# A change to a kernel

A Trainium2 kernel in raw Bass. Each change is traced through the code before it is run; then its result is given, and at the end why.

## The inputs

From the reference program:

~~~python
kernel_name = 'mk_xattn_ffn_d2_seqx_r4_07a3d7'
~~~

The reference program's inputs, by name, type and shape:

~~~text
x: float32 [4, 1024, 256]
ctx_1024: float32 [4, 154, 256]
mask_BxSxS2_ik1: int32 [4, 1024, 154]
mask_Bx1xSxS2_ff0: float32 [4, 1, 1024, 154]
L0_xattn_w_q: float32 [256, 256]
L0_xattn_b_q: float32 [256]
L0_xattn_w_k: float32 [256, 256]
L0_xattn_b_k: float32 [256]
L0_xattn_w_v: float32 [256, 256]
L0_xattn_b_v: float32 [256]
L0_xattn_w_o: float32 [256, 256]
L0_xattn_b_o: float32 [256]
L0_ffn_Wg: float32 [8, 256]
L0_ffn_W1: float32 [8, 512, 256]
L0_ffn_W2: float32 [8, 512, 256]
L0_ffn_W3: float32 [8, 256, 512]
L1_xattn_wo_w: float32 [256, 256]
L1_xattn_wo_b: float32 [256]
L1_ffn_w_gate: float32 [704, 256]
L1_ffn_w_up: float32 [704, 256]
L1_ffn_w_down: float32 [256, 704]
~~~

## The kernel

This version passes the check below. Parts that the changes do not touch are left out, as marked.

~~~python
from contextlib import ExitStack, contextmanager
import numpy as np
import concourse.bass as bass
from concourse import mybir
F32, F32R, BF16, I32, U32 = (mybir.dt.float32, mybir.dt.float32r, mybir.dt.bfloat16, mybir.dt.int32,
                             mybir.dt.uint32)
ALU = mybir.AluOpType
ACT = mybir.ActivationFunctionType
AX = mybir.AxisListType
P = 128
LOG_P = 7
B, S, D = 4, 1024, 256
# ... lines 13 to 15 left out
NT = TOK // P
BLK = 512
NB = TOK // BLK
TPB = BLK // P
KC = D // P
# ... lines 21 to 33 left out
def layer_norm(nc, sb, sem, stats, tag):
    total, gap, spread = sb("ln_total", [P, NT]), sb("ln_gap", [P, NT]), sb("ln_spread", [P, NT])
    var, sd, inv = sb("ln_var", [P, NT]), sb("ln_sd", [P, NT]), sb("ln_inv", [P, NT])
# ... lines 37 to 39 left out
    def vector(e):
# ... lines 41 to 62 left out
        e.scalar_tensor_tensor(out=shift[:], in0=total[:], scalar=-0.5, in1=rstd[:], op0=ALU.mult,
                               op1=ALU.mult).then_inc(norm_ready, 1)
# ... lines 65 to 76 left out
    def sem(name):
        used.append(nc.alloc_semaphore(name=prefix + name))
        return used[-1]
# ... lines 80 to 82 left out
def constants(nc, ident, ident_b):
    with ExitStack() as ctx:
        sem = ctx.enter_context(stage_semaphores(nc, "id_"))
        zeroed, drawn = sem("zeroed"), sem("drawn")
        block = ctx.enter_context(nc.Block())
        @block.gpsimd
        def _(e):
            e.memset(ident[:], 0.0).then_inc(zeroed, 1)
            e.wait_ge(zeroed, 1)
            e.affine_select(out=ident[:], in_=ident[:], compare_op=ALU.not_equal, fill=1.0, base=0,
                            pattern=[[-1, P]], channel_multiplier=1).then_inc(drawn, 1)
            e.wait_ge(drawn, 1)
            e.tensor_copy(ident_b[:], ident[:]).then_inc(drawn, 1)
def prepare_keys(nc, X, stats, x, ctxT, wkT, bk, wvT, bv, key_parts, v_dram):
    with ExitStack() as ctx:
        def sb(name, shape, dt=F32):
            return ctx.enter_context(nc.sbuf_tensor("pk_" + name, shape, dt))
        sem = ctx.enter_context(stage_semaphores(nc, "pk_"))
# ... lines 101 to 113 left out
        block = ctx.enter_context(nc.Block())
        @block.sync
        def _(e):
            e.dma_start(cT[:], ctxT.rearrange("(c p) t -> p c t", p=P)).then_inc(w_loaded, 16)
            e.dma_start(wk[:], wkT.rearrange("(c p) t -> p c t", p=P)).then_inc(w_loaded, 16)
            e.dma_start(wv[:], wvT.rearrange("(c p) t -> p c t", p=P)).then_inc(w_loaded, 16)
            e.dma_start(bks[:], bk).then_inc(w_loaded, 16)
            e.dma_start(bvs[:], bv.partition_broadcast(P)).then_inc(w_loaded, 16)
            for q in range(4):
                e.dma_start(X[:, q * 8:q * 8 + 8, :], x[q * 8:q * 8 + 8].rearrange("n p d -> p n d")
                            ).then_inc(x_loaded[q], 16)
            for l, steps in ((1, 4), (0, 8)):
                e.wait_ge(cut, steps)
                for i in range(3):
                    e.dma_start(key_parts[l, i].rearrange("(c p) t -> p c t", p=P), parts[l][:, i, :, :]
                                ).then_inc(stored, 16)
            e.wait_ge(v_taken, 2 * B)
            for b in range(B):
                e.dma_start(v_dram[b, 0:KM, :], vm[:, b, :]).then_inc(stored, 16)
                e.dma_start(v_dram[b, KM:SK, :], vr[:, b, :]).then_inc(stored, 16)
            e.wait_ge(stored, 16 * (6 + 2 * B))
        @block.tensor
        def _(e):
            e.wait_ge(w_loaded, 80)
            for m in range(KC):
                for a in range(2):
                    for c in range(KC):
                        mm = e.matmul(ps[:, 2 * m + a, 0:half], wk[:, c, m * P:(m + 1) * P],
                                      cT[:, c, a * half:(a + 1) * half], start=(c == 0), stop=(c == KC - 1))
                    mm.then_inc(k_ready, 1)
            for b in range(B):
                if b >= 2:
                    e.wait_ge(v_taken, 2 * (b - 1))
                for r, (lo, n) in enumerate(((0, KM), (KM, KR))):
                    for c in range(KC):
                        mm = e.matmul(ps[0:n, 4 + 2 * (b % 2) + r, 0:D], cT[:, c, b * SK + lo:b * SK + lo + n],
                                      wv[:, c, :], start=(c == 0), stop=(c == KC - 1))
                    mm.then_inc(v_ready, 1)
        @block.vector
        def _(e):
            e.wait_ge(w_loaded, 80)
            def split(src, p, n):
                e.tensor_copy(p[:, 0], src).then_inc(cut, 1)
                e.wait_ge(cut, n + 1)
                e.tensor_tensor(rest[:], src, p[:, 0], ALU.subtract).then_inc(cut, 1)
# ... lines 159 to 161 left out
                e.tensor_tensor(p[:, 2], rest[:], p[:, 1], ALU.subtract).then_inc(cut, 1)
                e.wait_ge(cut, n + 4)
            def quarter_stats(q):
                e.wait_ge(x_loaded[q], 16)
                with e.Fori(0, NT // 16) as i:
                    for t in range(4):
                        tile_stats(e, X, stats, q * (NT // 4) + 4 * i + t).then_inc(x_stats, 1)
            split(cT[:], parts[1], 0)
            quarter_stats(0)
            for m in range(KC):
                for a in range(2):
                    e.wait_ge(k_ready, 2 * m + a + 1)
                    e.tensor_scalar(kf[:, m, a * half:(a + 1) * half], ps[:, 2 * m + a, 0:half],
                                    bks[:, m:m + 1], DK ** -0.5, ALU.add, ALU.mult).then_inc(k_taken, 1)
# ... lines 176 to 186 left out
def prepare_queries(nc, X, stats, ident, query_parts, wqT=None, bq=None):
    tag = "q0_" if wqT is not None else "q1_"
    with ExitStack() as ctx:
        def sb(name, shape, dt=F32):
            return ctx.enter_context(nc.sbuf_tensor(tag + name, shape, dt))
        sem = ctx.enter_context(stage_semaphores(nc, tag))
        project = wqT is not None
        rstd, shift, norm_ready, ln_vector, ln_scalar = layer_norm(nc, sb, sem, stats, "")
# ... lines 195 to 197 left out
        tp = ctx.enter_context(nc.psum_tensor(tag + "tp", [P, 2, KC, BLK], F32))
        qp = ctx.enter_context(nc.psum_tensor(tag + "qp", [P, 2, KC, BLK], F32))
        src = qp if project else tp
        w_loaded, zero_bias = sem("w_loaded"), sem("zero_bias")
        xn_ready, tp_ready, xnT_ready, qp_ready = (sem(s) for s in ("xn_ready", "tp_ready", "xnT_ready", "qp_ready"))
# ... lines 203 to 205 left out
        block = ctx.enter_context(nc.Block())
        @block.sync
        def _(e):
            if project:
                e.dma_start(wq[:], wqT.rearrange("(c p) t -> p c t", p=P)).then_inc(w_loaded, 16)
                e.dma_start(bqs[:], bq).then_inc(w_loaded, 16)
            with e.Fori(0, NB // 2) as i:
                for k in range(2):
                    e.wait_ge(part2, 2 * i + k + 1)
                    for c in range(3):
                        e.dma_start(query_parts[c].rearrange("(m p) t -> p m t", p=P)[
                            :, :, bass.ts(2 * i + k, BLK)], parts[:, k, c, :, :]).then_inc(stored[k], 16)
            for k in range(2):
                e.wait_ge(stored[k], 48 * (NB // 2))
        @block.scalar
        def _(e):
# ... lines 222 to 224 left out
            def normalise(i, k):
                for t in range(TPB):
                    e.activation(xn[:, k, t, :], X[:, (2 * i + k) * TPB + t, :], ACT.Identity,
                                 bias=shift[:, bass.ds((2 * i + k) * TPB + t, 1)],
                                 scale=rstd[:, bass.ds((2 * i + k) * TPB + t, 1)]).then_inc(xn_ready, 1)
            with e.Fori(0, NB // 2) as i:
                for k in range(2):
                    e.wait_ge(tp_ready, 2 * i)
# ... lines 233 to 242 left out
        def _(e):
            if project:
                e.wait_ge(w_loaded, 32)
            with e.Fori(0, NB // 2) as i:
                for k in range(2):
# ... lines 248 to 253 left out
                    mm.then_inc(tp_ready, 1)
# ... lines 255 to 264 left out
        def _(e):
# ... lines 266 to 271 left out
            with e.Fori(0, NB // 2) as i:
                if project:
                    for k in range(2):
                        e.wait_ge(tp_ready, 2 * i + k + 1)
# ... lines 276 to 288 left out
def attention(nc, tag, X, stats, ident, ident_b, query_parts, key_parts, v_dram, mask, maskT, woT, bo, exact_mask, relu):
    MDT = F32R if exact_mask else BF16
    NMP = 2 if exact_mask else 1
    with ExitStack() as ctx:
        def sb(name, shape, dt=F32):
            return ctx.enter_context(nc.sbuf_tensor(tag + name, shape, dt))
        def pb(name, shape, dt=F32):
            return ctx.enter_context(nc.psum_tensor(tag + name, shape, dt))
        sem = ctx.enter_context(stage_semaphores(nc, tag))
# ... lines 298 to 347 left out
        block = ctx.enter_context(nc.Block())
# ... lines 349 to 408 left out
        def _(e):
# ... lines 410 to 421 left out
            e.tensor_copy(identm[:], ident[:]).then_inc(spread_set, 1)
            for j in range(4):
                e.tensor_copy(spread_f[0:32, 32 * j:32 * j + KR], ident[0:32, 0:KR]).then_inc(spread_set, 1)
            e.wait_ge(spread_set, 5)
            e.tensor_copy(spread[:], spread_f[:]).then_inc(spread_set, 1)
            def convert1(n, b, k):
# ... lines 428 to 432 left out
                e.tensor_scalar(M1[:, k], raw1[:, k], 0.0, NEG, ALU.is_equal, ALU.mult).then_inc(mask1_ready, 1)
            def convert2(n, b, k):
# ... lines 435 to 438 left out
                for m, (raw, out) in enumerate(pairs):
# ... lines 440 to 444 left out
                    else:
                        e.tensor_scalar(out[:, 0], raw, 0.0, NEG, ALU.is_equal, ALU.mult).then_inc(mask2_ready, 1)
# ... lines 447 to 473 left out
        def _(e):
# ... lines 475 to 527 left out
            def out(n, k, t, step, turned):
                T = TPB * n + t
# ... lines 530 to 553 left out
            def body(b, first, last):
                for k in range(2):
# ... lines 556 to 563 left out
                    for u in range(NU2):
# ... lines 565 to 574 left out
                        t, step = out_step(u)
# ... lines 576 to 583 left out
        def _(e):
# ... lines 585 to 600 left out
            def body(b, first, last):
                for k in range(2):
                    n = 2 * b + k
                    ahead, behind = not (last and k == 1), not (first and k == 0)
                    for u in range(NU2):
# ... lines 606 to 612 left out
                        t, step = out_step(u)
# ... lines 614 to 622 left out
        def _(e):
# ... lines 624 to 636 left out
            def cut_max(n, b, k):
# ... lines 638 to 642 left out
                e.tensor_scalar(p[0], rmax[:, k], -1.0, None, ALU.mult).then_inc(nparts_step, 1)
                e.wait_ge(nparts_step, 5 * n + 1)
                e.scalar_tensor_tensor(out=r[0], in0=rmax[:, k], scalar=-1.0, in1=p[0], op0=ALU.mult,
                                       op1=ALU.subtract).then_inc(nparts_step, 1)
# ... lines 647 to 649 left out
                e.tensor_tensor(r[1], r[0], p[1], ALU.subtract).then_inc(nparts_step, 1)
                e.wait_ge(nparts_step, 5 * n + 4)
                e.tensor_copy(p[2], r[1]).then_inc(nparts_step, 1)
            def normalise(T):
# ... lines 654 to 657 left out
                e.reciprocal(rsum[:], y[:, :, DK]).then_inc(rsum_ready, 1)
# ... lines 659 to 661 left out
                e.tensor_tensor(cn[:].rearrange("p (h d) -> p h d", h=H), y[:, :, 0:DK],
                                rsum[:].unsqueeze(2).to_broadcast([P, H, DK]), ALU.mult).then_inc(cn_ready, 1)
            def residual(T):
# ... lines 665 to 667 left out
                e.tensor_tensor(o[:], Y1[:, D:2 * D], bos[:], ALU.add).then_inc(o_taken, 1)
                e.wait_ge(o_taken, T + 1)
                e.scalar_tensor_tensor(out=X[:, T, :], in0=o[:], scalar=0.0, in1=X[:, T, :],
                                       op0=ALU.max if relu else ALU.add, op1=ALU.add).then_inc(x_ready, 1)
                e.wait_ge(x_ready, T + 1)
                tile_stats(e, X, stats, T).then_inc(x_stats, 1)
# ... lines 674 to 685 left out
            def body(b, first, last):
                if not first:
                    copy_keys(b)
                for k in range(2):
                    n = 2 * b + k
                    ahead, behind = not (last and k == 1), not (first and k == 0)
                    for u in range(NU2):
# ... lines 693 to 696 left out
                                cut_max(n + 1, b + k, 1 - k)
                        t, step = out_step(u)
                        if behind and step == 0:
                            normalise(TPB * (n - 1) + t)
                        if behind and step == 2:
                            residual(TPB * (n - 1) + t)
            batches(e, body)
            for t in range(TPB):
# ... lines 705 to 716 stand in the diff
        W3 = outer.enter_context(nc.sbuf_tensor("m_W3", [P, NE, FC, D], F32))
        best = outer.enter_context(nc.sbuf_tensor("m_best", [P, NT, 8], F32))
        best_i = outer.enter_context(nc.sbuf_tensor("m_best_i", [P, NT, 8], U32))
        row_of = outer.enter_context(nc.sbuf_tensor("m_row_of", [P, MB], U32))
        gate_of = outer.enter_context(nc.sbuf_tensor("m_gate_of", [P, MB], F32))
        expert_of = outer.enter_context(nc.sbuf_tensor("m_expert_of", [P, MB], I32))
# ... lines 723 to 729 stand in the diff
            return ctx.enter_context(nc.sbuf_tensor("r_" + name, shape, dt))
        sem = ctx.enter_context(stage_semaphores(nc, "r_"))
        rstd, shift, norm_ready, ln_vector, ln_scalar = layer_norm(nc, sb, sem, stats, "")
        xn, xnT, wg = sb("xn", [P, 2, TPB, D]), sb("xnT", [P, 2, KC, BLK]), sb("wg", [P, KC, NE])
        top, top_i = sb("top", [P, 2, TPB, 8]), sb("top_i", [P, 2, TPB, 8], U32)
        zero = sb("zero", [P, D])
        tp = ctx.enter_context(nc.psum_tensor("r_tp", [P, 2, KC, BLK], F32))
# ... lines 737 to 740 left out
        xn_ready, tp_ready, xnT_ready, lg_ready, best_ready, index_ready = (
            sem(s) for s in ("xn_ready", "tp_ready", "xnT_ready", "lg_ready", "best_ready", "index_ready"))
        acc_v = acc_dram[0:TOK].rearrange("(t p) d -> p t d", p=P)
        xn_v = xn_dram[0:TOK].rearrange("(t p) d -> p t d", p=P)
        block = ctx.enter_context(nc.Block())
        @block.sync
        def _(e):
            e.dma_start(wg[:], wgT.rearrange("(c p) t -> p c t", p=P)).then_inc(wg_loaded, 16)
            e.dma_start(acc_v, X[:]).then_inc(stored, 16)
            e.wait_ge(zeroed, 1)
            e.dma_start(acc_dram[TOK:TOK + P, :], zero[:]).then_inc(stored, 16)
            e.dma_start(xn_dram[TOK:TOK + P, :], zero[:]).then_inc(stored, 16)
            with e.Fori(0, NB // 2) as i:
                for k in range(2):
                    e.wait_ge(xn_ready, TPB * (2 * i + k + 1))
                    e.dma_start(xn_v[:, bass.ts(2 * i + k, TPB), :], xn[:, k]).then_inc(xn_stored[k], 16)
                    x = 2 * i + k
                    e.dma_start(W1[:, x], w1T[x].rearrange("(c p) f -> p c f", p=P)).then_inc(w_loaded, 16)
                    e.dma_start(W2[:, x], w2T[x].rearrange("(c p) f -> p c f", p=P)).then_inc(w_loaded, 16)
                    e.dma_start(W3[:, x], w3T[x].rearrange("(c p) f -> p c f", p=P)).then_inc(w_loaded, 16)
            e.wait_ge(stored, 48)
            for k in range(2):
                e.wait_ge(xn_stored[k], 16 * (NB // 2))
            e.wait_ge(w_loaded, 48 * NE)
        @block.scalar
        def _(e):
            ln_scalar(e)
            e.wait_ge(norm_ready, 1)
            with e.Fori(0, NB // 2) as i:
                for k in range(2):
                    e.wait_ge(tp_ready, 2 * i)
                    e.wait_ge(xn_stored[k], 16 * i)
                    for t in range(TPB):
                        T = (2 * i + k) * TPB + t
                        e.activation(xn[:, k, t, :], X[:, T, :], ACT.Identity, bias=shift[:, bass.ds(T, 1)],
                                     scale=rstd[:, bass.ds(T, 1)]).then_inc(xn_ready, 1)
        @block.tensor
        def _(e):
            e.wait_ge(wg_loaded, 16)
            with e.Fori(0, NB // 2) as i:
                for k in range(2):
# ... lines 782 to 787 left out
                    mm.then_inc(tp_ready, 1)
# ... lines 789 to 798 left out
        def _(e):
            e.memset(zero[:], 0.0).then_inc(zeroed, 1)
            ln_vector(e)
            with e.Fori(0, NB // 2) as i:
                for k in range(2):
                    e.wait_ge(tp_ready, 2 * i + k + 1)
# ... lines 805 to 807 left out
                for k in range(2):
# ... lines 809 to 818 left out
                    e.tensor_copy(best[:, bass.ts(n, TPB), :], top[:, k]).then_inc(kept, 1)
                    e.tensor_copy(best_i[:, bass.ts(n, TPB), :], top_i[:, k]).then_inc(kept, 1)
            e.wait_ge(kept, 2 * NB)
def sort_pairs(nc, ident, best, best_i, row_of, gate_of, expert_of):
    with ExitStack() as ctx:
        def sb(name, shape, dt=F32):
            return ctx.enter_context(nc.sbuf_tensor("s_" + name, shape, dt))
        sem = ctx.enter_context(stage_semaphores(nc, "s_"))
        count_i, count = sb("count_i", [P, P], I32), sb("count", [P, P])
        token_i, token1 = sb("token_i", [P, NT], I32), sb("token1", [P, NT])
        empty_i, empty = sb("empty_i", [P, 1], I32), sb("empty", [P, 1])
        before, ones = sb("before", [P, P], BF16), sb("ones", [P, P], BF16)
# ... lines 831 to 851 left out
        step, hot_ready, hot_used = sem("step"), sem("hot_ready"), sem("hot_used")
        block = ctx.enter_context(nc.Block())
        @block.gpsimd
        def _(e):
            e.iota(count_i[:], pattern=[[1, P]], base=0, channel_multiplier=0).then_inc(drawn, 1)
            e.iota(token_i[:], pattern=[[P, NT]], base=1, channel_multiplier=1).then_inc(drawn, 1)
            e.iota(empty_i[:], pattern=[[0, 1]], base=TOK, channel_multiplier=1).then_inc(drawn, 1)
            e.memset(before_f[:], 0.0).then_inc(drawn, 1)
            e.memset(ones[:], 1.0).then_inc(const_ready, 1)
            e.memset(zeros[:], 0.0).then_inc(const_ready, 1)
            e.memset(ones_f[:], 1.0).then_inc(const_ready, 1)
            e.wait_ge(drawn, 4)
            e.affine_select(out=before_f[:], in_=before_f[:], compare_op=ALU.is_ge, fill=1.0, base=0,
                            pattern=[[-1, P]], channel_multiplier=1).then_inc(drawn, 1)
            e.wait_ge(drawn, 5)
            e.tensor_copy(before[:], before_f[:]).then_inc(const_ready, 1)
            e.tensor_copy(count[:], count_i[:]).then_inc(const_ready, 1)
            e.tensor_copy(token1[:], token_i[:]).then_inc(const_ready, 1)
            e.tensor_copy(empty[:], empty_i[:]).then_inc(const_ready, 1)
        @block.scalar
        def _(e):
            e.wait_ge(diff_ready, 1)
            e.activation(ediff[:], diff[:], ACT.Exp).then_inc(ediff_ready, 1)
        @block.tensor
        def _(e):
            e.wait_ge(const_ready, 7)
            e.wait_ge(both_ready, 1)
            m = both[:].rearrange("p t e -> p (t e)")
            e.matmul(ps[:, 0, 0:NT * NE], before[:], m, start=True, stop=True)
            e.matmul(ps[:, 1, 0:NT * NE], ones[:], m, start=True, stop=True).then_inc(counts_ready, 1)
            e.matmul(ps[:, 2, 0:P], zeros[:], zeros[:], start=True, stop=False, skip_group_check=True)
            e.matmul(ps[:, 2, P:2 * MB], zeros[:], zeros[:, 0:2 * MB - P], start=False, stop=False,
                     skip_group_check=True)
            with e.Fori(0, NT // 2) as i:
                for k in range(2):
                    e.wait_ge(hot_ready, 3 * TOP * (2 * i + k + 1))
                    for c in range(TOP):
                        mm = e.matmul(ps[:, 2, 0:2 * MB], who[:, k, c, :],
                                      what[:, k, c].rearrange("p a b -> p (a b)"), start=False, stop=False,
                                      skip_group_check=True)
                    mm.then_inc(hot_used, 1)
        @block.vector
        def _(e):
            steps = [0]
            def chain(ins):
                steps[0] += 1
                ins.then_inc(step, 1)
                e.wait_ge(step, steps[0])
            e.tensor_tensor(diff[:], best[:, :, 1], best[:, :, 0], ALU.subtract).then_inc(diff_ready, 1)
# ... lines 901 to 905 left out
            e.tensor_tensor(both[:], one_hot[:, 0], one_hot[:, 1], ALU.add).then_inc(both_ready, 1)
# ... lines 907 to 933 left out
            chain(e.tensor_tensor(passed[:], b_end[:].unsqueeze(1).to_broadcast([P, MB, NE]),
                                  count[:, 0:MB].unsqueeze(2).to_broadcast([P, MB, NE]), ALU.is_le))
            chain(e.tensor_reduce(passed_n[:], passed[:], AX.X, ALU.add))
            chain(e.tensor_scalar(expert_of[:], passed_n[:], float(NE - 1), None, ALU.min))
            with e.Fori(0, NT // 2) as i:
                for k in range(2):
                    T = 2 * i + k
                    e.wait_ge(hot_used, 2 * i)
                    for c in range(TOP):
                        no = block_no[:, c, bass.ds(T, 1)]
                        e.tensor_scalar(who[:, k, c, :], count[:], in_block[:, c, bass.ds(T, 1)], None,
                                        ALU.is_equal).then_inc(hot_ready, 1)
                        e.tensor_scalar(what[:, k, c, 0], count[:, 0:MB], no, token1[:, bass.ds(T, 1)],
                                        ALU.is_equal, ALU.mult).then_inc(hot_ready, 1)
                        e.tensor_scalar(what[:, k, c, 1], count[:, 0:MB], no, gate[:, c, bass.ds(T, 1)],
                                        ALU.is_equal, ALU.mult).then_inc(hot_ready, 1)
            e.wait_ge(hot_used, NT)
            chain(e.tensor_copy(gate_of[:], ps[:, 2, MB:2 * MB]))
            chain(e.tensor_scalar(filled[:], ps[:, 2, 0:MB], 0.0, None, ALU.is_equal))
            chain(e.tensor_scalar(row_f[:], filled[:], empty[:, 0:1], -1.0, ALU.mult, ALU.add))
# ... lines 954 to 960 stand in the diff
        def pb(name, shape):
            return ctx.enter_context(nc.psum_tensor("e_" + name, shape, F32))
        sem = ctx.enter_context(stage_semaphores(nc, "e_"))
        row_in, row_out = sb("row_in", [P, 2, 1], U32), sb("row_out", [P, 2, 1], U32)
        xg, xgT = sb("xg", [P, 2, D]), sb("xgT", [P, 2, KC, P])
        act, hid, hidT = sb("act", [P, 2, FE]), sb("hid", [P, 2, FE]), sb("hidT", [P, 2, FC, P])
        y = sb("y", [P, 2, D])
        xt = pb("xt", [P, BLK])
        h1, h2 = pb("h1", [P, 2, BLK]), pb("h2", [P, 2, BLK])
        ht, yp = pb("ht", [P, BLK]), pb("yp", [P, BLK])
        gathered = [sem(f"gathered{k}") for k in range(2)]
        in_ready, out_ready, xt_ready, xgT_ready, h_ready, act_ready, hid_ready, ht_ready, hidT_ready, yp_ready, \
            y_ready, added, x_stats = (sem(s) for s in (
# ... lines 974 to 979 stand in the diff
                    body(e, j, j % 2, j // 2)
                with e.Fori(1, (MB - 4) // 2) as i:
                    body(e, 2 * i + 1, 1, i)
                    body(e, 2 * i + 2, 0, i + 1)
                for j in range(MB - 3, MB):
                    body(e, j, j % 2, j // 2)
            return run
        def is_first(j):
            return isinstance(j, int) and j == 0
        def there(j, ahead):
            return not (isinstance(j, int) and j + ahead >= MB)
        def late(j, n):
            return not (isinstance(j, int) and j < n)
        block = ctx.enter_context(nc.Block())
        @block.gpsimd
        def _(e):
            def gather(j, k):
# ... lines 997 to 999 left out
                e.indirect_dma_start(out=xg[:, k, :], out_offset=None, in_=xn_dram,
                                     in_offset=bass.IndirectOffsetOnAxis(ap=row_in[:, k, :], axis=0)
                                     ).then_inc(gathered[k], 16)
            def add(j, k):
# ... lines 1004 to 1007 left out
                e.indirect_dma_start(out=acc_dram, out_offset=bass.IndirectOffsetOnAxis(ap=row_out[:, k, :], axis=0),
                                     in_=y[:, k, :], in_offset=None, compute_op=ALU.add).then_inc(added, 16)
            def body(e, j, k, nth):
                if there(j, 2):
                    gather(j + 2, k)
                if not is_first(j):
                    add(j - 1, 1 - k)
            gather(0, 0)
            gather(1, 1)
            blocks(body)(e)
            add(MB - 1, 1)
# ... lines 1019 to 1024 stand in the diff
                            acc_dram[0:TOK].rearrange("(q t p) d -> q p t d", q=4, p=P)[q]).then_inc(loaded[q], 16)
        @block.tensor
        def _(e):
            def turn_x(j, k, nth):
                e.wait_ge(gathered[k], 16 * (nth + 1))
                if late(j, 1):
                    e.wait_ge(xgT_ready, j)
                for c in range(KC):
                    mm = e.transpose(xt[:, c * P:(c + 1) * P], xg[:, k, c * P:(c + 1) * P], ident[:])
                mm.then_inc(xt_ready, 1)
            def hidden(j, k):
                x = e.value_load(expert_of[0:1, bass.ds(j, 1)], min_val=0, max_val=NE - 1)
# ... lines 1037 to 1039 left out
                for h, W in ((h1, W1), (h2, W2)):
                    for c in range(KC):
                        mm = e.matmul(h[:, k, :], xgT[:, k, c, :],
                                      W[:, bass.ds(x, 1), c, :].rearrange("p e f -> p (e f)"), start=(c == 0),
# ... lines 1044 to 1073 left out
        def _(e):
            def context(j, k):
                e.wait_ge(xt_ready, j + 1)
                if late(j, 2):
                    e.wait_ge(h_ready, 2 * (j - 1))
                e.activation(xgT[:, k].rearrange("p c t -> p (c t)"), xt[:, 0:D], ACT.Copy).then_inc(xgT_ready, 1)
            def body(e, j, k, nth):
                e.wait_ge(h_ready, 2 * j + 1)
                if late(j, 2):
                    e.wait_ge(hid_ready, j - 1)
                e.activation(act[:, k, :], h1[:, k, :], ACT.Silu).then_inc(act_ready, 1)
                if there(j, 1):
                    context(j + 1, 1 - k)
                e.wait_ge(ht_ready, j + 1)
                if late(j, 2):
                    e.wait_ge(yp_ready, j - 1)
                e.activation(hidT[:, k].rearrange("p c t -> p (c t)"), ht[:], ACT.Copy).then_inc(hidT_ready, 1)
            context(0, 0)
            blocks(body)(e)
        @block.vector
        def _(e):
            def row_for_gather(j, k, nth):
                if late(j, 2):
                    e.wait_ge(gathered[k], 16 * nth)
                e.tensor_copy(row_in[:, k, :], row_of[:, bass.ds(j, 1)]).then_inc(in_ready, 1)
            def out(j, k):
                if late(j, 2):
                    e.wait_ge(added, 16 * (j - 1))
                e.tensor_copy(row_out[:, k, :], row_of[:, bass.ds(j, 1)]).then_inc(out_ready, 1)
# ... lines 1103 to 1108 stand in the diff
                e.wait_ge(act_ready, j + 1)
                e.wait_ge(h_ready, 2 * j + 2)
                if late(j, 2):
                    e.wait_ge(ht_ready, j - 1)
# ... lines 1113 to 1118 stand in the diff
            out(MB - 1, 1)
            for q in range(4):
                e.wait_ge(loaded[q], 16)
                with e.Fori(0, NT // 16) as i:
# ... lines 1123 to 1169 stand in the diff
                n = P if f < FIC - 1 else LAST
# ... lines 1171 to 1211 stand in the diff
        @block.scalar
        def _(e):
            for i, (_, m, n, out) in enumerate(jobs):
# ... lines 1215 to 1221 stand in the diff
        def pb(name, shape):
# ... lines 1223 to 1229 stand in the diff
        q_h = [quantiser(sb, f"qh{k}", FI) for k in range(2)]
        xq, xqT = sb("xq", [P, 2, D]), sb("xqT", [P, 2, KC, P])
        act, hid, hq, hqT = sb("act", [P, 2, FI]), sb("hid", [P, FI]), sb("hq", [P, 2, FI]), sb("hqT", [P, 2, FIC, P])
        o = sb("o", [P, 2, D])
        gate, up = pb("gate", [P, 2, BLK]), pb("up", [P, 2, BLK])
        xt, ht, yp = pb("xt", [P, BLK]), pb("ht", [P, 2, BLK]), pb("yp", [P, BLK])
        xn_ready, x_measured, x_step, xq_ready, xt_ready, xqT_ready, x_chain = (sem(s) for s in (
            "xn_ready", "x_measured", "x_step", "xq_ready", "xt_ready", "xqT_ready", "x_chain"))
        gu_ready, act_ready, hid_ready, h_chain, h_rounded, hq_ready, ht_ready, hqT_ready = (sem(s) for s in (
            "gu_ready", "act_ready", "hid_ready", "h_chain", "h_rounded", "hq_ready", "ht_ready", "hqT_ready"))
        yp_ready, o_ready = sem("yp_ready"), sem("o_ready")
        stored = [sem(f"stored{k}") for k in range(2)]
        def late(t, n):
            return not (isinstance(t, int) and t < n)
        def steps(body):
# ... lines 1245 to 1255 left out
        block = ctx.enter_context(nc.Block())
        @block.scalar
        def _(e):
            ln_scalar(e)
            e.wait_ge(norm_ready, 1)
            def normalise(t, k):
                if late(t, 2):
                    e.wait_ge(x_measured, t - 1)
                e.activation(xn[:, k, :], X[:, t, :], ACT.Identity, bias=shift[:, bass.ds(t, 1)],
                             scale=rstd[:, bass.ds(t, 1)]).then_inc(xn_ready, 1)
            def x_T(t, k):
                e.wait_ge(xt_ready, t + 1)
                if late(t, 2):
                    e.wait_ge(gu_ready, 2 * (t - 1))
                e.activation(xqT[:, k].rearrange("p c t -> p (c t)"), xt[:, 0:D], ACT.Copy).then_inc(xqT_ready, 1)
            def silu(t, k):
                e.wait_ge(gu_ready, 2 * t + 1)
# ... lines 1273 to 1276 left out
            def h_T(t, k):
# ... lines 1278 to 1283 left out
                e.activation(hqT[0:LAST, k, 5, :], ht[0:LAST, 1, P:2 * P], ACT.Copy).then_inc(hqT_ready, 1)
# ... lines 1285 to 1299 left out
        def _(e):
            ln_vector(e)
            def measure_x(t, k):
# ... lines 1303 to 1305 left out
                count = [6 * t]
                def chain(ins):
                    count[0] = count[0] + 1
                    ins.then_inc(x_chain, 1)
                    e.wait_ge(x_chain, count[0])
                fp4_measure(e, q_x[k], xn[:, k, :], chain).then_inc(x_measured, 1)
            def hidden(t, k):
                e.wait_ge(act_ready, t + 1)
                e.wait_ge(gu_ready, 2 * t + 2)
                if late(t, 1):
                    e.wait_ge(h_rounded, t)
                e.tensor_tensor(hid[:].rearrange("p (a f) -> p a f", a=2), up[:, :, 0:HALF],
                                act[:, k, :].rearrange("p (a f) -> p a f", a=2), ALU.mult).then_inc(hid_ready, 1)
# ... lines 1319 to 1321 left out
                count = [8 * t]
                def chain(ins):
                    count[0] = count[0] + 1
                    ins.then_inc(h_chain, 1)
                    e.wait_ge(h_chain, count[0])
                chain(fp4_measure(e, q_h[k], hid[:], chain))
                fp4_round(e, q_h[k], chain).then_inc(h_rounded, 1)
            def residual(t, k, half):
# ... lines 1330 to 1332 left out
                e.tensor_tensor(o[:, k, :], yp[:, 0:D], X[:, t, :], ALU.add).then_inc(o_ready, 1)
# ... lines 1334 to 1344 left out
        def _(e):
            def finish_x(t, k):
                e.wait_ge(x_measured, t + 1)
                if late(t, 2):
                    e.wait_ge(xt_ready, t - 1)
                count = [2 * t]
                def chain(ins):
                    count[0] = count[0] + 1
                    ins.then_inc(x_step, 1)
                    e.wait_ge(x_step, count[0])
                chain(fp4_round(e, q_x[k], chain))
                fp4_rescale(e, q_x[k], xq[:, k, :]).then_inc(xq_ready, 1)
            def finish_hidden(t, k):
                e.wait_ge(h_rounded, t + 1)
                if late(t, 2):
                    e.wait_ge(ht_ready, t - 1)
                fp4_rescale(e, q_h[k], hq[:, k, :]).then_inc(hq_ready, 1)
            def body(e, t, k, half):
                if there(t, 2):
                    finish_x(t + 2, k)
                if there(t, 0):
                    finish_hidden(t, k)
            finish_x(0, 0)
            finish_x(1, 1)
            steps(body)(e)
        @block.tensor
        def _(e):
# ... lines 1372 to 1378 left out
            def gate_up(t, k):
                e.wait_ge(xqT_ready, t + 1)
                for s, (ps, read) in enumerate(((gate, act_ready), (up, hid_ready))):
# ... lines 1382 to 1388 left out
                    mm.then_inc(gu_ready, 1)
# ... lines 1390 to 1417 left out
            steps(body)(e)
        @block.sync
        def _(e):
            def body(e, t, k, half):
                if there(t, -2):
                    e.wait_ge(o_ready, t - 1)
                    e.dma_start(y[t - 2], o[:, k, :]).then_inc(stored[k], 16)
            steps(body)(e)
            for k in range(2):
                e.wait_ge(stored[k], 16 * (NT // 2))
def xattn_ffn_kernel(nc, a, out):
    with ExitStack() as ctx:
        X = ctx.enter_context(nc.sbuf_tensor("X", [P, NT, D], F32))
        stats = ctx.enter_context(nc.sbuf_tensor("stats", [P, NT, 6], F32))
        ident = ctx.enter_context(nc.sbuf_tensor("ident", [P, P], F32))
        ident_b = ctx.enter_context(nc.sbuf_tensor("ident_b", [P, P], BF16))
        def dram(name, shape, dt=F32):
            return nc.dram_tensor(name, shape, dt, kind="Internal").ap()
        key_parts = dram("key_parts", (2, 3, D, CTX), BF16)
# ... lines 1437 to 1442 stand in the diff
        prepare_queries(nc, X, stats, ident, query_parts, a["wqT"], a["bq"])
# ... lines 1444 to 1450 stand in the diff
                      a["mask1"].rearrange("b o (t p) s -> (b o t) p s", p=P),
# ... lines 1452 to 1458 stand in the diff
                def _(e):
                    e.dma_start(y.rearrange("n p d -> p n d"), X[:]).then_inc(dbg, 16)
                    e.wait_ge(dbg, 16)
STAGES = 4
def kernel(**inputs):
    import numpy as _np
    import concourse.bacc as _bacc
# ... lines 1466 to 1469 left out
    laid = {
# ... lines 1471 to 1476 left out
        "wgT": arr("L0_ffn_Wg").T, "w1T": arr("L0_ffn_W1").transpose(0, 2, 1),
        "w2T": arr("L0_ffn_W2").transpose(0, 2, 1), "w3T": arr("L0_ffn_W3").transpose(0, 2, 1),
# ... lines 1479 to 1491 left out
~~~

## The check

Each version is built for the chip and then run in the instruction-level simulator with its race detector on. The run must end, and the outputs must be finite and agree with the reference within bounds. A version can fail by a data race, a semaphore race, a deadlock, NaN or inf, wrong values, a read of memory that it has not written, or a refusal by the build. The simulator fills memory that was never written with NaN and refuses most reads of bytes that still belong to an earlier tile.

## Change 1, to the kernel above

~~~diff
--- before.py
+++ after.py
@@ -705,12 +705,56 @@
                 normalise(TPB * (NB - 1) + t)
                 residual(TPB * (NB - 1) + t)
             e.wait_ge(x_stats, NT)
+FI = 704
+FIC = -(-FI // P)
+LAST = FI - (FIC - 1) * P
+HALF = FI // 2
+QB = 16
+ROUND = 1.5 * 2.0 ** 22
+TIE_DOWN = 1.0 - 2.0 ** -22
+EXPONENT = 0x7F800000
+def quantiser(sb, name, width):
+    blocks = [sb(f"{name}_{s}", [P, width // QB]) for s in ("amax", "scale", "inv")]
+    return (*blocks, sb(f"{name}_v", [P, width]), sb(f"{name}_m", [P, width]))
+def by_block(ap):
+    return ap.rearrange("p (b q) -> p b q", q=QB)
+def over_block(q, ap):
+    return ap.unsqueeze(2).to_broadcast([P, q[0].shape[1], QB])
+def fp4_measure(e, q, src, chain):
+    amax, scale, inv, v, m = q
+    chain(e.tensor_reduce(amax[:], by_block(src), AX.X, ALU.max, apply_absolute_value=True))
+    chain(e.tensor_scalar(scale[:], amax[:], 1.0 / 6.0, 1e-12, ALU.mult, ALU.max))
+    chain(e.reciprocal(inv[:], scale[:]))
+    chain(e.tensor_scalar(inv[:], inv[:], TIE_DOWN, None, ALU.mult))
+    chain(e.tensor_tensor(by_block(v[:]), by_block(src), over_block(q, inv[:]), ALU.mult))
+    chain(e.tensor_scalar(m[:].bitcast(I32), v[:].bitcast(I32), EXPONENT, None, ALU.bitwise_and))
+    return e.tensor_scalar(m[:], m[:], 1.0, ROUND, ALU.max, ALU.mult)
+def fp4_round(e, q, chain):
+    v, m = q[3:]
+    chain(e.tensor_tensor(v[:], v[:], m[:], ALU.add))
+    return e.tensor_tensor(v[:], v[:], m[:], ALU.subtract)
+def fp4_rescale(e, q, out):
+    return e.tensor_tensor(by_block(out), by_block(q[3][:]), over_block(q, q[1][:]), ALU.mult)
+GU, DN = 2 * FIC * D, KC * FI
+def fp4_weights(fw):
+    return (fw[:, 0:GU].rearrange("p (a d) -> p a d", d=D),
+            fw[:, GU:GU + DN].rearrange("p (a f) -> p a f", f=FI))
+def load_fp4_weights(e, fw, w_gate, w_up, w_down, loaded):
+    gu, dn = fp4_weights(fw)
+    for s, w in enumerate((w_gate, w_up)):
+        e.dma_start(gu[:, s * FIC:s * FIC + FIC - 1, :],
+                    w[0:(FIC - 1) * P, :].rearrange("(f p) d -> p f d", p=P)).then_inc(loaded, 16)
+        e.dma_start(gu[0:LAST, s * FIC + FIC - 1, :], w[(FIC - 1) * P:FI, :]).then_inc(loaded, 16)
+    for c in range(KC):
+        e.dma_start(dn[:, c, :], w_down[c * P:(c + 1) * P, :]).then_inc(loaded, 16)
 NE, FE = 8, 512
 FC = FE // P
 TOP = 2
 MB = (TOP * TOK + NE * (P - 1)) // P + 1
 assert MB % 2 == 0
-def mixture_of_experts(nc, X, stats, ident, xn_dram, acc_dram, wgT, w1T, w2T, w3T):
+WSHARE = -(-(GU + DN) // (MB // 2 - 3) // QB) * QB
+FW = WSHARE * (MB // 2 - 3)
+def mixture_of_experts(nc, X, stats, ident, xn_dram, acc_dram, wgT, w1T, w2T, w3T, fw, w_gate, w_up, w_down):
     with ExitStack() as outer:
         W1 = outer.enter_context(nc.sbuf_tensor("m_W1", [P, NE, KC, FE], F32))
         W2 = outer.enter_context(nc.sbuf_tensor("m_W2", [P, NE, KC, FE], F32))
@@ -723,7 +767,8 @@
         w_loaded = outer.enter_context(nc.semaphore("m_w_loaded"))
         route(nc, X, stats, ident, xn_dram, acc_dram, wgT, w1T, w2T, w3T, W1, W2, W3, best, best_i, w_loaded)
         sort_pairs(nc, ident, best, best_i, row_of, gate_of, expert_of)
-        experts(nc, X, stats, ident, xn_dram, acc_dram, W1, W2, W3, row_of, gate_of, expert_of)
+        experts(nc, X, stats, ident, xn_dram, acc_dram, W1, W2, W3, row_of, gate_of, expert_of, fw,
+                w_gate, w_up, w_down)
 def route(nc, X, stats, ident, xn_dram, acc_dram, wgT, w1T, w2T, w3T, W1, W2, W3, best, best_i, w_loaded):
     with ExitStack() as ctx:
         def sb(name, shape, dt=F32):
@@ -954,7 +999,8 @@
             chain(e.tensor_tensor(row_f[:], row_f[:], ps[:, 2, 0:MB], ALU.add))
             chain(e.tensor_tensor(row_f[:], row_f[:], filled[:], ALU.add))
             chain(e.tensor_copy(row_of[:], row_f[:]))
-def experts(nc, X, stats, ident, xn_dram, acc_dram, W1, W2, W3, row_of, gate_of, expert_of):
+def experts(nc, X, stats, ident, xn_dram, acc_dram, W1, W2, W3, row_of, gate_of, expert_of, fw,
+            w_gate, w_up, w_down):
     with ExitStack() as ctx:
         def sb(name, shape, dt=F32):
             return ctx.enter_context(nc.sbuf_tensor("e_" + name, shape, dt))
@@ -974,6 +1020,8 @@
                 "in_ready", "out_ready", "xt_ready", "xgT_ready", "h_ready", "act_ready", "hid_ready", "ht_ready",
                 "hidT_ready", "yp_ready", "y_ready", "added", "x_stats"))
         loaded = [sem(f"loaded{q}") for q in range(4)]
+        fw_zeroed, fw_loaded, fw_step = sem("fw_zeroed"), sem("fw_loaded"), sem("fw_step")
+        share = quantiser(sb, "share", WSHARE)
         def blocks(body):
             def run(e):
                 for j in range(3):
@@ -1019,6 +1067,8 @@
             e.wait_ge(added, 16 * MB)
         @block.sync
         def _(e):
+            e.wait_ge(fw_zeroed, 1)
+            load_fp4_weights(e, fw, w_gate, w_up, w_down, fw_loaded)
             e.wait_ge(added, 16 * MB)
             for q in range(4):
                 e.dma_start(X[:, q * (NT // 4):(q + 1) * (NT // 4), :],
@@ -1103,6 +1153,19 @@
                 e.wait_ge(yp_ready, j + 1)
                 e.tensor_scalar(y[:, k, :], yp[:, 0:D], gate_of[:, bass.ds(j, 1)], None, ALU.mult
                                 ).then_inc(y_ready, 1)
+            count = [0]
+            def chain(ins):
+                ins.then_inc(fw_step, 1)
+                count[0] = count[0] + 1
+                e.wait_ge(fw_step, count[0])
+            def quantise_share(i, part):
+                src = fw[:, bass.ts(i, WSHARE)]
+                if part == 0:
+                    count[0] = 10 * i
+                    chain(fp4_measure(e, share, src, chain))
+                else:
+                    chain(fp4_round(e, share, chain))
+                    chain(fp4_rescale(e, share, src))
             def body(e, j, k, nth):
                 if there(j, 2):
                     row_for_gather(j + 2, k, nth + 1)
@@ -1113,6 +1176,9 @@
                 e.tensor_tensor(hid[:, k, :], h2[:, k, :], act[:, k, :], ALU.mult).then_inc(hid_ready, 1)
                 if not is_first(j):
                     out(j - 1, 1 - k)
+                if not isinstance(j, int):
+                    quantise_share(nth - 1 - (1 - k), 1 - k)
+            e.memset(fw[:], 0.0).then_inc(fw_zeroed, 1)
             row_for_gather(0, 0, 0)
             row_for_gather(1, 1, 0)
             blocks(body)(e)
@@ -1123,47 +1189,12 @@
                     for t in range(4):
                         tile_stats(e, X, stats, q * (NT // 4) + 4 * i + t).then_inc(x_stats, 1)
             e.wait_ge(x_stats, NT)
-FI = 704
-FIC = -(-FI // P)
-LAST = FI - (FIC - 1) * P
-HALF = FI // 2
-QB = 16
-ROUND = 1.5 * 2.0 ** 22
-TIE_DOWN = 1.0 - 2.0 ** -22
-EXPONENT = 0x7F800000
-def quantiser(sb, name, width):
-    blocks = [sb(f"{name}_{s}", [P, width // QB]) for s in ("amax", "scale", "inv")]
-    return (*blocks, sb(f"{name}_v", [P, width]), sb(f"{name}_m", [P, width]))
-def by_block(ap):
-    return ap.rearrange("p (b q) -> p b q", q=QB)
-def over_block(q, ap):
-    return ap.unsqueeze(2).to_broadcast([P, q[0].shape[1], QB])
-def fp4_measure(e, q, src, chain):
-    amax, scale, inv, v, m = q
-    chain(e.tensor_reduce(amax[:], by_block(src), AX.X, ALU.max, apply_absolute_value=True))
-    chain(e.tensor_scalar(scale[:], amax[:], 1.0 / 6.0, 1e-12, ALU.mult, ALU.max))
-    chain(e.reciprocal(inv[:], scale[:]))
-    chain(e.tensor_scalar(inv[:], inv[:], TIE_DOWN, None, ALU.mult))
-    chain(e.tensor_tensor(by_block(v[:]), by_block(src), over_block(q, inv[:]), ALU.mult))
-    chain(e.tensor_scalar(m[:].bitcast(I32), v[:].bitcast(I32), EXPONENT, None, ALU.bitwise_and))
-    return e.tensor_scalar(m[:], m[:], 1.0, ROUND, ALU.max, ALU.mult)
-def fp4_round(e, q, chain):
-    v, m = q[3:]
-    chain(e.tensor_tensor(v[:], v[:], m[:], ALU.add))
-    return e.tensor_tensor(v[:], v[:], m[:], ALU.subtract)
-def fp4_rescale(e, q, out):
-    return e.tensor_tensor(by_block(out), by_block(q[3][:]), over_block(q, q[1][:]), ALU.mult)
-def quantise_weights(nc, ident, w_gate, w_up, w_down, wguT, wdT):
+def transpose_weights(nc, ident, fw, wguT, wdT):
     with ExitStack() as ctx:
-        def sb(name, shape, dt=F32):
-            return ctx.enter_context(nc.sbuf_tensor("w_" + name, shape, dt))
         sem = ctx.enter_context(stage_semaphores(nc, "w_"))
-        gu = sb("gu", [P, 2 * FIC, D])
-        dn = sb("dn", [P, KC, FI])
-        q_gu, q_dn = quantiser(sb, "qgu", 2 * FIC * D), quantiser(sb, "qdn", KC * FI)
+        gu, dn = fp4_weights(fw)
         tp = ctx.enter_context(nc.psum_tensor("w_tp", [P, 8, BLK], F32))
-        cleared, loaded, step, gu_ready, dn_ready, tp_ready, tp_read = (
-            sem(s) for s in ("cleared", "loaded", "step", "gu_ready", "dn_ready", "tp_ready", "tp_read"))
+        tp_ready, tp_read = sem("tp_ready"), sem("tp_read")
         jobs = []
         for s in range(2):
             for f in range(FIC):
@@ -1171,41 +1202,14 @@
                 for c in range(KC):
                     jobs.append((gu[0:n, s * FIC + f, c * P:(c + 1) * P], P, n,
                                  wguT[:, c, s * FI + f * P:s * FI + f * P + n]))
-        n_gu = len(jobs)
         for c in range(KC):
             for f in range(FIC):
                 n = P if f < FIC - 1 else LAST
                 jobs.append((dn[:, c, f * P:f * P + n], n, P, wdT[0:n, f, c * P:(c + 1) * P]))
         block = ctx.enter_context(nc.Block())
-        @block.sync
-        def _(e):
-            for c in range(KC):
-                e.dma_start(dn[:, c, :], w_down[c * P:(c + 1) * P, :]).then_inc(loaded, 16)
-            e.wait_ge(cleared, 1)
-            for s, w in enumerate((w_gate, w_up)):
-                e.dma_start(gu[:, s * FIC:s * FIC + FIC - 1, :],
-                            w[0:(FIC - 1) * P, :].rearrange("(f p) d -> p f d", p=P)).then_inc(loaded, 16)
-                e.dma_start(gu[0:LAST, s * FIC + FIC - 1, :], w[(FIC - 1) * P:FI, :]).then_inc(loaded, 16)
-        @block.vector
-        def _(e):
-            steps = [0]
-            def chain(ins):
-                steps[0] += 1
-                ins.then_inc(step, 1)
-                e.wait_ge(step, steps[0])
-            e.memset(gu[:], 0.0).then_inc(cleared, 1)
-            e.wait_ge(loaded, 96)
-            for q, w, ready in ((q_gu, gu[:].rearrange("p a d -> p (a d)"), gu_ready),
-                                (q_dn, dn[:].rearrange("p a d -> p (a d)"), dn_ready)):
-                chain(fp4_measure(e, q, w, chain))
-                chain(fp4_round(e, q, chain))
-                fp4_rescale(e, q, w).then_inc(ready, 1)
         @block.tensor
         def _(e):
-            e.wait_ge(gu_ready, 1)
             for i, (src, m, n, _) in enumerate(jobs):
-                if i == n_gu:
-                    e.wait_ge(dn_ready, 1)
                 if i >= 8:
                     e.wait_ge(tp_read, i - 7)
                 e.transpose(tp[0:m, i % 8, 0:n], src, ident[0:src.shape[0], 0:src.shape[0]]).then_inc(tp_ready, 1)
@@ -1215,7 +1219,7 @@
                 e.wait_ge(tp_ready, i + 1)
                 e.activation(out, tp[0:m, i % 8, 0:n], ACT.Copy).then_inc(tp_read, 1)
             e.wait_ge(tp_read, len(jobs))
-def fp4_feed_forward(nc, X, stats, ident, w_gate, w_up, w_down, y):
+def fp4_feed_forward(nc, X, stats, ident, fw, y):
     with ExitStack() as ctx:
         def sb(name, shape, dt=F32):
             return ctx.enter_context(nc.sbuf_tensor("f_" + name, shape, dt))
@@ -1223,7 +1227,7 @@
             return ctx.enter_context(nc.psum_tensor("f_" + name, shape, F32))
         sem = ctx.enter_context(stage_semaphores(nc, "f_"))
         wguT, wdT = sb("wguT", [P, KC, 2 * FI]), sb("wdT", [P, FIC, D])
-        quantise_weights(nc, ident, w_gate, w_up, w_down, wguT, wdT)
+        transpose_weights(nc, ident, fw, wguT, wdT)
         rstd, shift, norm_ready, ln_vector, ln_scalar = layer_norm(nc, sb, sem, stats, "f_")
         xn = sb("xn", [P, 2, D])
         q_x = [quantiser(sb, f"qx{k}", D) for k in range(2)]
@@ -1437,6 +1441,7 @@
         query_parts = dram("query_parts", (3, D, TOK), BF16)
         v_dram = dram("v_dram", (B, SK, D))
         xn_dram, acc_dram = dram("xn_dram", (TOK + P, D)), dram("acc_dram", (TOK + P, D))
+        fw = ctx.enter_context(nc.sbuf_tensor("fw", [P, FW], F32))
         constants(nc, ident, ident_b)
         prepare_keys(nc, X, stats, a["x"].rearrange("b (t p) d -> (b t) p d", p=P), a["ctxT"], a["wkT"], a["bk"],
                      a["wvT"], a["bv"], key_parts, v_dram)
@@ -1444,7 +1449,8 @@
         attention(nc, "a0_", X, stats, ident, ident_b, query_parts, key_parts[0], v_dram,
                   a["mask0"].rearrange("b (t p) s -> (b t) p s", p=P), a["mask0T"], a["woT"], a["bo"], False, False)
         if STAGES >= 2:
-            mixture_of_experts(nc, X, stats, ident, xn_dram, acc_dram, a["wgT"], a["w1T"], a["w2T"], a["w3T"])
+            mixture_of_experts(nc, X, stats, ident, xn_dram, acc_dram, a["wgT"], a["w1T"], a["w2T"], a["w3T"],
+                           fw, a["w_gate"], a["w_up"], a["w_down"])
         if STAGES >= 3:
             prepare_queries(nc, X, stats, ident, query_parts)
             attention(nc, "a1_", X, stats, ident, ident_b, query_parts, key_parts[1], a["ctx"],
@@ -1452,7 +1458,7 @@
                       a["mask1T"], a["wo1T"], a["bo1"], True, True)
         y = out.rearrange("b (t p) d -> (b t) p d", p=P)
         if STAGES >= 4:
-            fp4_feed_forward(nc, X, stats, ident, a["w_gate"], a["w_up"], a["w_down"], y)
+            fp4_feed_forward(nc, X, stats, ident, fw, y)
         else:
             with nc.semaphore("dbg") as dbg, nc.Block() as block:
                 @block.sync
~~~

### Trace

1. Inventory of the diff, in order.
 - Hunk 1 moves the fp4 constants and helpers ahead of the mixture. It adds `GU`, `DN`, `fp4_weights`, `load_fp4_weights`, `WSHARE` and `FW`, and new arguments.
 - Hunks 2 and 3 pass `fw` and three weight tensors into `experts`.
 - Hunk 4 adds semaphores `fw_zeroed`, `fw_loaded`, `fw_step` and SBUF scratch `share`.
 - Hunk 5 makes sync wait for `fw_zeroed` and then load the weights, ahead of its `added` wait.
 - Hunks 6 and 7 add a vector `chain` and `quantise_share`, a call to it in `body`, and a memset of `fw`.
 - Hunks 8 to 10 turn `quantise_weights` into `transpose_weights`. They remove its sync and vector blocks, and the tensor waits `gu_ready` and `dn_ready`.
 - The remaining hunks allocate `fw` `[P, FW]` for the whole kernel and change the calls.

2. Do the sizes fit together? TOK = 4096, so `MB` = (8192 + 1016)//128 + 1 = 71 + 1 = 72. That gives `MB // 2 - 3` = 33. FIC = 6, LAST = 64, GU = 2·6·256 = 3072, DN = 2·704 = 1408, sum 4480. `-(GU + DN) // 33` is -136, and `// 16` gives -9, so `WSHARE` = 144 and `FW` = 144·33 = 4752, which covers 4480. The quantisation blocks of 16 divide 144, 256, 704 and 3072, so no block straddles a share, a weight row or the gate/down boundary. The 272 padding columns are zeroed by the memset. The scale there is max(0, 1e-12), so the reciprocal stays finite.

3. Does the loop visit every share exactly once? `Fori(1, (MB - 4) // 2)` is `Fori(1, 34)`. The peeled tail starts at MB-3 = 69, so the loop must end at j = 2·33+2 = 68, which means i = 1..33, or 33 trips. First call in a trip: k = 1, nth = i, so share i-1, part 0. Second: k = 0, nth = i+1, so share (i+1)-1-1 = i-1, part 1. At i = 1 it is share 0, at i = 17 share 16, at i = 33 share 32, whose columns 4608 to 4751 end at `FW`. The peeled trips have integer j and skip the call. Coverage is complete.

4. Do the chain's counts match? `count[0] = 10 * i` starts part 0. `fp4_measure` makes six inner `chain` calls and its returned instruction is chained too: 7. Part 1 has one inner chain in `fp4_round`, its returned instruction, and the rescale: 3. Ten per share, so trip 1 waits for values 1 to 10, trip 2 starts at 11, and the last ends at 330. Each wait is met by the instruction just ahead of it on the same queue, so no deadlock arises from it. `v` and `m` survive from part 0 to part 1 because only this vector code writes `share`.

5. Are the new operands legal? All are SBUF operands on VectorE, with the instruction forms the old quantiser had. No PSUM is added in the experts stage, and the DMAs are plain loads into 128, 64 or 128 partitions. Space in `experts`: W1, W2, W3 take 32768 bytes each = 98304; X 32768; `fw` 19008; `share` about 1.3 KB; the other listed tensors about 22 KB. The total is near 174 KB against roughly 208 KiB usable. The attention stages now also hold `fw`, but their allocations are left out, so that total cannot be formed and is not counted.

6. Which waits left with the removed blocks? The old vector block had `e.wait_ge(loaded, 96)` between the six weight loads and the first `fp4_measure`. The old sync block had `e.wait_ge(cleared, 1)` ahead of the gate and up loads. The tensor block had `gu_ready` and `dn_ready`. The clear is replaced: `e.wait_ge(fw_zeroed, 1)` now precedes `load_fp4_weights`, so every DMA write follows the memset. The tensor waits may go because `transpose_weights` runs in a later stage than the quantising. The `loaded` wait still needs a counterpart.

7. What waits for `fw_loaded`? The six DMAs (four for gate and up, two for down) raise it to 96. The sync block then has `e.wait_ge(added, 16 * MB)`, which counts the scatter DMAs and not these. The vector block is printed in full between listing and diff: `row_for_gather`, `out`, the scaling of `y`, `chain`, `quantise_share`, `body`, the memset, the calls and the closing statistics. None of its lines names `fw_loaded`. Gpsimd, tensor and scalar code gained no line in this diff, and the semaphore is new, so none of them can wait on it.

8. Could another chain of waits order the loads before the reads? Vector's waits before share 0 are on `gathered`, `added`, `act_ready`, `h_ready`, `ht_ready`, `yp_ready` and its own `fw_step`. Gathers come from the gpsimd queue and read `xn_dram`; the expert results depend on them and on W1 to W3. None of those producers waits for the weight loads. The sync queue raises nothing else that vector waits on until `loaded[q]`, which vector meets only after `blocks(body)(e)`.

9. Could elapsed time serve? At j = 3, i = 1, vector executes `tensor_reduce(amax[:], by_block(src), ...)` on `fw[:, 0:144]`, while the first gate load writes `fw[:, 0:1280]`. The loads are likely to have landed after three expert blocks, yet nothing guarantees it. The Trainium skill states for DMA that only the full semaphore increment shows that the data has landed, and that the engines are unsynchronised apart from semaphores. The read in part 0 and the in-place rescale write in part 1 are both unordered with the DMA write. A detector that works from ordering sees this however the timing falls.

10. Remaining places. If the loads were late, the shares would quantise zeros and the load would then put raw weights over them: wrong values, but only on some schedules. `fw_loaded` also reaches the end of the stage unawaited; how `stage_semaphores` disposes of it is left out, so nothing is concluded there. The transposes read `gu[0:n]` with n = 64 for the last chunk, which is inside the view.

11. Weighing. The sizes, loop coverage and chain counts hold. The missing counterpart of `e.wait_ge(loaded, 96)` leaves DMA writes to `fw` unordered with VectorE reads and writes on every schedule, first met at share 0 in the j = 3 body. Wrong values and trouble with the unawaited semaphore are only possible, and come later. The forecast is a data race on `fw`.

Verdict before the run: it fails with a data race (chance of passing: 4 in 100).

### Result

The version failed with a data race.

~~~text
RaceCondition: Single-core race (core 0)
READ(fw) without proper synchronization with prior op WRITE(fw) that updates e_fw_loaded to 16, but this READ only waited on e_fw_loaded >= 0 since its last clear or decrement (8 increments before that are not counted). The prior op is SDMA packets on HWDGE queue of SP (qSPDynamicHW) engines 0,1,2,3,4,5,6,7,8,9,10,11,12,13,14,15 (#371 on engine 0).
Prior Instruction I-6033 :  SP DMACopy wait:S[e_fw_zeroed]>=1 out=[dt.float32@fw_set:[[4752, 128], [256, 5], [1, 256]]] in=[dt.float32@in_w_gate_set:[[256, 128], [32768, 5], [1, 256]]] queue=qSPDynamicHW mode=Copy oob_is_err=True cce_op=AluOpType.bypass single_packet=False ant_dge_precooked=True  update:S[e_fw_loaded]+=16
Current Instruction I-6877 : DVE TensorReduce out=[dt.float32@e_share_amax_set:[[9, 128], [1, 9]]] in=[dt.float32@fw_set:R[DVE_tmp_6884][[4752, 128], [16, 9], [1, 16]]] op=AluOpType.max axis=AxisListType.X apply_absolute_value=True  update:S[e_fw_step]++1
~~~

## Trying a fix

Steps 6, 7 and 9 found it: the prior write I-6033 is the first gate load, raising e_fw_loaded to 16; the reader I-6877 is share 0's TensorReduce, with e_fw_loaded >= 0. A repair needs VectorE to wait for 96; block 2, the last peeled one before the loop, suffices.

~~~diff
--- before.py
+++ after.py
@@ -1177,4 +1177,6 @@
                 if not is_first(j):
                     out(j - 1, 1 - k)
+                if isinstance(j, int) and j == 2:
+                    e.wait_ge(fw_loaded, 96)
                 if not isinstance(j, int):
                     quantise_share(nth - 1 - (1 - k), 1 - k)
~~~

Six loads add 16 each, so 96 means that all have landed before VectorE enters the loop, and every share's read and rescale follow. The loads wait only for fw_zeroed, which the memset raises earlier on the same vector queue, so no cycle arises. No space is added. What remains is a second fault behind the first, in the loop's register-valued chain counts, in the transposes, or in the attention stages, whose space total is unknown. Chance of passing: 88 in 100.

The patched version passed the check.

The run confirms that waiting for 96 removes the race and that the loop's counts, the transposes and the space pass with it; the patched version was not run on a chip. The patch cures the fault and keeps the change whole. It gives up overlap between the later loads and the first shares. The forecast still held the attention "space total" open, though the failing version had already been built with `fw`.

## Why change 1 failed

The rule comes from the Trainium skill's pages: engines run unsynchronised, and a load is known to have landed only once its semaphore has its full increment. Before the change, `e.wait_ge(loaded, 96)` ahead of `fp4_measure` kept the quantiser's reads and its in-place writes behind the six loads. After it, nothing on VectorE waits for `fw_loaded`, and no other chain of waits orders the loads before `quantise_share`.

A chip has the same hazard: a late load leaves zeros quantised, or raw weights over the result. The three expert blocks before the loop order nothing here. The failing version was not run on a chip.

The trace in hindsight. The forecast was right. Steps 6 to 9 decided it, from the dropped `e.wait_ge(loaded, 96)` to the unordered `tensor_reduce` on `fw`. Recounting gives MB 72, WSHARE 144, FW 4752, 33 trips and 10 chain steps per share; the operand patterns in the message agree with the share width and the total.

Two steps are false in a detail. Step 1: "Hunks 8 to 10 turn `quantise_weights` into `transpose_weights`"; hunks 8 and 9 do, and hunk 10 changes the signature of `fp4_feed_forward`. Step 8 lists `fw_step` among vector's waits before share 0, but `chain` waits only after it has issued an instruction, so the first `fw_step` wait follows the `tensor_reduce` of share 0; the finding is unchanged.

Step 5 left the attention space open and step 10 the unawaited semaphore. The failing version was built before it raced, which settles the space, and the patched version waits for `fw_loaded`, so that doubt does not apply to it. Step 9's "likely to have landed" is a guess; the finding does not rest on it.

To carry over. When a DMA load moves to another stage, list each wait of the old consumer and find its counterpart in the new one, or the ordering that makes it unnecessary, as a later stage did for `gu_ready` and `dn_ready`.
